# A change to a kernel

A Trainium2 kernel in raw Bass. Each change is traced through the code before it is run; then its result is given, and at the end why.

## The inputs

From the reference program:

~~~python
kernel_name = 'mk_conv_attn_hybrid_d4_conv_nchw128_r4_3234c6'
~~~

The reference program's inputs, by name, type and shape:

~~~text
x: float32 [8, 32, 16, 16]
L0_conv_w_off: float32 [18, 32, 3, 3]
L0_conv_b_off: float32 [18]
L0_conv_w_dcn: float32 [32, 32, 3, 3]
L1_conv_conv_w: float32 [16, 32, 3, 3]
L1_conv_bn1_g: float32 [16]
L1_conv_bn1_b: float32 [16]
L1_conv_bn1_m: float32 [16]
L1_conv_bn1_v: float32 [16]
L1_conv_cg1_w: float32 [1, 16, 1, 1]
L1_conv_cg1_b: float32 [1]
L1_conv_cgbn_g: float32 [1]
L1_conv_cgbn_b: float32 [1]
L1_conv_cgbn_m: float32 [1]
L1_conv_cgbn_v: float32 [1]
L1_conv_cg2_w: float32 [16, 1, 1, 1]
L1_conv_cg2_b: float32 [16]
L1_conv_tau: float32 [8, 1, 1]
L2_attn_ln_w: float32 [32]
L2_attn_ln_b: float32 [32]
L2_attn_w_qkv: float32 [32, 384]
L2_attn_w_out: float32 [128, 32]
L2_attn_b_out: float32 [32]
L2_attn_res_w: float32 [8, 1, 33, 1]
L2_ffn_gate_w: float32 [16, 32]
L2_ffn_gate_b: float32 [16]
L2_ffn_weight1: float32 [16, 33, 128]
L2_ffn_weight2: float32 [16, 129, 32]
L3_attn_v_matrix: float32 [4, 8, 1, 32, 32]
L3_attn_q_matrix: float32 [4, 8, 1, 32, 32]
L3_ffn_ffn_w1: float32 [33, 19, 32, 128]
L3_ffn_ffn_b1: float32 [33, 19, 128]
L3_ffn_ffn_w2: float32 [33, 19, 128, 32]
L3_ffn_ffn_b2: float32 [33, 19, 32]
L3_ffn_wq: float32 [33, 19, 32, 32]
L3_ffn_wk: float32 [33, 19, 32, 32]
L3_ffn_wv: float32 [33, 19, 32, 32]
L3_ffn_wo: float32 [33, 19, 32, 32]
L3_ffn_attn_mask: bool [33, 19]
L3_ffn_ffn_mask: bool [33, 19]
~~~

## The kernel

This version passes the check below. Parts that the changes do not touch are left out, as marked.

~~~python
from contextlib import ExitStack
import numpy as np
import concourse.bass as bass
from concourse import mybir
from concourse.alu_op_type import AluOpType as ALU
F32 = mybir.dt.float32
I32 = mybir.dt.int32
U32 = mybir.dt.uint32
ACT = mybir.ActivationFunctionType
AX = mybir.AxisListType
B, C, HH, WW = 8, 32, 16, 16
N = HH * WW
P = 128
BI, BG, PT = 4, 2, 2
KK = 9
NOFF = 2 * KK
CH = 16
HEADS, DH, LM = 8, 16, 16
PINV = 6
KRES = 33
EXP, HID = 16, 128
LAYERS, LHEADS = 4, 8
# ... lines 23 to 27 left out
LATE = 16 * 10
W32 = {}
_at = 0
for _n, _k in (("off", KK * NOFF), ("dcn", KK * C), ("conv", KK * CH), ("qkv", 3 * P), ("gate", EXP), ("ln", 2),
               ("v", LAYERS * LHEADS * C), ("q", LAYERS * LHEADS * C)):
# ... lines 33 to 47 stand in the diff
ROW_COLS = NOFF + C
TOEP_PAD = 512
# ... lines 50 to 56 stand in the diff
    "l2_sum", "l2_std", "sm2_in", "sm2_exp", "sum_sq", "abs", "cg_act", "gated", "inv_sq", "toT_mm",
    "ct_in", "ct_mm", "ct_ev",
# ... lines 59 to 66 stand in the diff
    "la_g", "la_gev", "la_h", "la_hevA", "la_hevD", "la_qbd", "la_r", "la_w", "la_t", "la_tev",
# ... lines 68 to 79 left out
    def link(self, ins):
        self.n += 1
        ins.then_inc(self.sem, 1)
        self.eng.wait_ge(self.sem, self.n)
    def restart(self):
        self.eng.sem_clear(self.sem)
        self.n = 0
def build(nc, x, cst, w32, par, rows, toep, w_out, moe_w1, moe_w2, moe_b2, am, fm, keys, rec_a, rec_b, out):
    ctx = ExitStack()
    with ctx:
        def sb(name, cols, dt=F32, parts=P):
            return ctx.enter_context(nc.sbuf_tensor(name, [parts, cols], dt))[:, :]
        S = {n: ctx.enter_context(nc.semaphore(n)) for n in SEMS}
        ps = [ctx.enter_context(nc.psum_tensor(f"ps{i}", [P, 512], F32))[:, :] for i in range(8)]
        xC = sb("xC", 512)
        cstb = sb("cstb", CST_COLS)
        w32b = sb("w32b", W32_COLS)
        parb = sb("parb", len(PAR))
# ... lines 98 to 104 left out
        def cst_(n):
            return cstb[:, CST[n][0]:CST[n][1]]
        def w32_(n):
            return w32b[:, W32[n][0]:W32[n][1]]
        def par_(n):
            return parb[:, PAR.index(n):PAR.index(n) + 1]
        def row_(n):
            return rowb[:, ROWS[n][0]:ROWS[n][1]]
        ident, mask4, mask8, iota = cst_("ident"), cst_("mask4"), cst_("mask8"), cst_("iota")
        dft = cst_("dft").rearrange("p (t n) -> p t n", t=PT)
# ... lines 115 to 118 left out
        xn = ar(18856, BG * N)
        offC = ar(19368, BG * N)
        dcn_bd = ar(13312, BI * KK * C).rearrange("p (b n) -> p b n", b=BI)
        xp = sb("xp", BG * 22 * 22).rearrange("p (g y x) -> p g y x", g=BG, y=22)
        off_bd = sb("off_bd", KK * BI * NOFF).rearrange("p (k b o) -> p k b o", k=KK, b=BI)
        conv_bd = sb("conv_bd", KK * BI * CH).rearrange("p (k b o) -> p k b o", k=KK, b=BI)
        gate_bd = sb("gate_bd", BI * EXP).rearrange("p (b o) -> p b o", b=BI)
        cgw = sb("cgw", P)
        base2 = sb("base2", PT * NOFF).rearrange("p (t o) -> p t o", t=PT)
        zeros = sb("zeros", P)
        x1C = sb("x1C", 512)
        small = sb("small", 512)
        T = sb("T", 512)
        t0 = sb("t0", 512)
# ... lines 133 to 140 left out
        SQ = ar(13312, 4096).rearrange("p (c q n) -> p c q n", c=B, q=PT)
        yx = ar(17408, 288).rearrange("p (t b o) -> p t b o", t=PT, b=B)
        Gst = ar(17696, 512).rearrange("p (g t b o) -> p g t b o", g=BG, t=PT, b=BI)
        feat = sb("feat", N)
# ... lines 145 to 151 left out
        gT = ar(19968, 512).rearrange("p (a t n) -> p a t n", a=2, t=PT)
# ... lines 153 to 167 stand in the diff
        probs = sb("probs", N)
# ... lines 169 to 200 left out
        def expand16(compact):
            return compact.unsqueeze(2).to_broadcast([P, compact.shape[1], HEADS, 16])
        def mask8_for(nb):
            return mask8.unsqueeze(1).unsqueeze(3).to_broadcast([P, nb, HEADS, 16])
        def window(buf, g, y0, x0, rows):
            return buf[:, g, y0:y0 + rows, x0:x0 + WW]
        def arr3(a, k):
            return a.rearrange("p (j k) -> p j k", k=k)
# ... lines 209 to 229 left out
        def _(sp):
# ... lines 231 to 238 stand in the diff
            sp.dma_start(toepb, bass.AP(tensor=toep.tensor, offset=0, ap=[[1, P], [TOEP_PAD, HEADS], [1, 384]])
                         ).then_inc(S["late_in"], 16)
            sp.dma_start(woutb, w_out).then_inc(S["late_in"], 16)
            sp.dma_start(w1b.rearrange("d (e h) -> d e h", e=EXP), moe_w1).then_inc(S["late_in"], 16)
            sp.dma_start(w2b.rearrange("h (e o) -> h e o", e=EXP), moe_w2).then_inc(S["late_in"], 16)
# ... lines 244 to 269 left out
            sp.wait_ge(S["op_ev"], 1)
            fetch(None)
            routed(sp, step)
# ... lines 273 to 284 stand in the diff
                m = mask4.unsqueeze(1).unsqueeze(3).to_broadcast([P, k, BI, o])
# ... lines 286 to 291 stand in the diff
            pool.wait_ge(S["par_in"], SMALL)
            nc.gpsimd.tensor_tensor(base2, cst_("base").rearrange("p (t o) -> p t o", t=PT),
# ... lines 294 to 304 stand in the diff
                for g in range(BG):
                    pool.wait_ge(S["dcn_mm"], k * BG + g + 1)
                    nc.gpsimd.tensor_copy(Gst[:, g].rearrange("p t b o -> p (t b) o"),
                                          GS[:, g].rearrange("p t b k o -> p (t b) k o")[:, :, bass.ds(k, 1), :]
# ... lines 309 to 327 stand in the diff
            def stage_residual(bi):
                r4 = res.rearrange("p (t b n) -> p b t n", t=PT, b=BI)
                for t in range(PT):
                    ins = nc.gpsimd.tensor_copy(res_st.rearrange("p (g t) n -> p t g n", g=BG)[:, t],
# ... lines 332 to 365 left out
# ... lines 366 to 379 stand in the diff
                              start=(k == 0), stop=(k == KK - 1))
                last.then_inc(S["off_mm"], 1)
            pe.wait_ge(S["off_ev"], BG)
            for t in range(PT):
                for g in range(BG):
                    c0 = (t * BG + g) * BI * NOFF
                    last = tr(ps[2][:, c0:c0 + BI * NOFF],
                              offC[0:BI * NOFF, g * N + t * P:g * N + t * P + P],
# ... lines 388 to 393 stand in the diff
# ... lines 394 to 396 left out
# ... lines 397 to 405 stand in the diff
                for c in range(g * BI, g * BI + BI):
                    pe.wait_ge(S["prod"], k * B + c + 1)
                    pe.wait_ge(S["s_ev"], k * B + c + 1)
                    for q in range(PT):
                        for t in range(PT):
# ... lines 411 to 423 stand in the diff
                for odd in range(2):
                    k = pair * 2 + odd
                    transposes(k, 1)
                    products(k, 0)
# ... lines 428 to 451 stand in the diff
            pe.wait_ge(S["fft_ev"], FFT_EV["f2"])
# ... lines 453 to 463 stand in the diff
                    last = tr(ps[7][:, (a * PT + t) * P:(a * PT + t + 1) * P],
                              gated[:, a * N + t * P:a * N + t * P + P], ident)
# ... lines 466 to 471 left out
            for n, src in enumerate((outf, gatef)):
# ... lines 473 to 478 stand in the diff
            pe.wait_ge(S["late_in"], LATE)
            wq, wk = (w32_("qkv")[:, P * i:P * i + P] for i in range(2))
            pe.wait_ge(S["pool_bd"], 7)
# ... lines 482 to 508 left out
            for bi in range(BI):
                pe.wait_ge(S["a3T_ev"], bi + 1)
                for g in range(BG):
                    b = 2 * bi + g
                    for t in range(PT):
                        c0 = 512 * bi + (g * PT + t) * P
                        last = mm(ps[2 + b // 4][:, (b % 4) * P:(b % 4) * P + P], a3T[:, c0:c0 + P],
                                  V[:, c0:c0 + P], start=(t == 0), stop=(t == PT - 1))
# ... lines 517 to 531 stand in the diff
                        last = mm(ps[2 * t + h // 4][:, (h % 4) * P:(h % 4) * P + P], toepb[:, h, col:col + P],
# ... lines 533 to 577 stand in the diff
# ... lines 578 to 580 left out
            def transpose_a1(it):
                for bi in range(BI):
                    pe.wait_ge(S["a1_norm"], bi + 1)
                    pe.wait_ge(S["res_ev"], 2 * BI)
                    for j in range(4):
# ... lines 586 to 599 stand in the diff
                pe.wait_ge(S["w2_ev"] if bi < 2 else S["w2_evD"], 1)
                pe.wait_ge(S["a1T_ev"], BI)
# ... lines 602 to 613 left out
            for g in range(BG):
                for t in range(PT):
# ... lines 616 to 621 stand in the diff
            pe.wait_ge(S["pool_bd"], 6)
# ... lines 623 to 628 stand in the diff
# ... lines 629 to 635 left out
# ... lines 636 to 642 stand in the diff
# ... lines 643 to 655 left out
            mm(ps[7][:, 0:C], eo, ident[0:C, 0:C], start=False, stop=True).then_inc(S["eoT_mm"], 1)
            pe.wait_ge(S["eo_bd"], 1)
# ... lines 658 to 663 stand in the diff
                    c0 = (t * B + g * BI) * C
# ... lines 665 to 712 left out
            for t in range(PT):
                for g in range(BG):
                    c0 = (t * B + g * BI) * C
# ... lines 716 to 724 stand in the diff
# ... lines 725 to 776 left out
                with pe.If(ffn != 0):
# ... lines 778 to 789 left out
                    for bi in range(BI):
                        pe.wait_ge(S["f1_ev"], n * BI + bi + 1)
# ... lines 792 to 797 stand in the diff
# ... lines 798 to 800 left out
                    tr(ps[0][0:1, 0:C], hC[0:C, 0:1], ident[0:C, 0:C]).then_inc(S["op_mm"], 1)
# ... lines 802 to 805 left out
        def _(act):
            own = Own(act, S["act_own"])
            af = nc.scalar.activation
            def half_of(a, half):
                return a[:, 4 * half:4 * half + 4].rearrange("p b h m -> p (b h m)")
# ... lines 811 to 813 left out
# ... lines 814 to 821 stand in the diff
# ... lines 822 to 827 left out
            for t in range(PT):
# ... lines 829 to 831 left out
                af(v, v, ACT.Relu, bias=1.0, scale=-1.0).then_inc(S["hat"], 1)
            act.sem_inc(S["s_ev"], BI)
            def tap(k):
                for c in range(B):
                    act.wait_ge(S["tr"], k * B + B + c + 1)
# ... lines 837 to 847 stand in the diff
            af(F2, ps[3], ACT.Copy).then_inc(S["fft_ev"], 1)
            act.wait_ge(S["fft_mm"], FFT_MM["cg"])
            own.link(af(cg, ps[6][:, 0:N], ACT.Gelu, bias=small[:, 15:16], scale=small[:, 14:15]))
            af(cg, cg, ACT.Sigmoid, bias=par_("cg2_b"), scale=par_("cg2_w")).then_inc(S["cg_act"], 1)
# ... lines 852 to 884 left out
            for bi in range(BI):
                act.wait_ge(S["a3T_mm"], bi + 1)
                af(a3T[:, 512 * bi:512 * bi + 512], ps[4 + bi], ACT.Copy).then_inc(S["a3T_ev"], 1)
# ... lines 888 to 930 stand in the diff
            af(lnC, ps[0], ACT.Copy).then_inc(S["ao_ev"], 1)
# ... lines 932 to 994 left out
        def _(dve):
# ... lines 996 to 1023 left out
# ... lines 1024 to 1034 stand in the diff
            link(ts_(small[:, 8:9], par_("bn_v"), 1e-5, None, ALU.add))
            ts_(small[:, 9:10], par_("cgbn_v"), 1e-5, None, ALU.add).then_inc(S["var"], 1)
# ... lines 1037 to 1062 left out
            def tap(k):
                for c in range(B):
                    dve.wait_ge(S["tr"], k * B + c + 1)
                    hy = hat[:, :, c, bass.ds(k, 1), 0, :].rearrange("p t k q -> p t (k q)")
                    hx = hat[:, :, c, bass.ds(k, 1), 1, :].rearrange("p t k q -> p t (k q)")
# ... lines 1068 to 1079 stand in the diff
            link(v_.tensor_tensor_reduce(scr, F2, F2, 1.0, 0.0, ALU.mult, ALU.add, sm[:, 16:17]))
# ... lines 1081 to 1153 left out
            dve.wait_ge(S["a2_exp"], 1)
# ... lines 1155 to 1161 stand in the diff
            link(tt_(mr, mask8.unsqueeze(1).to_broadcast([P, B, HEADS]),
                     small[:, 96:104].unsqueeze(2).to_broadcast([P, B, HEADS]), ALU.mult))
            for n in range(2):
                ins = tt_(w3_bd[:, 4 * n:4 * n + 4], ps[2 + n].rearrange("p (b h e) -> p b h e", b=4, h=HEADS),
                          mr[:, 4 * n:4 * n + 4].unsqueeze(3).to_broadcast([P, 4, HEADS, DH]), ALU.mult)
                if n:
# ... lines 1168 to 1223 stand in the diff
            dve.wait_ge(S["res_ev"], 2 * BI)
# ... lines 1225 to 1227 left out
                tt_(v, v, ps[4 + bi], ALU.add).then_inc(S["oT_ev"], 1)
# ... lines 1229 to 1235 stand in the diff
            link(ts_(probs, ps[2][:, 0:N], par_("gate_b"), None, ALU.add))
            v_.tensor_reduce(small[:, 105:106], probs, AX.X, ALU.max, negate=True).then_inc(S["lg_max"], 1)
# ... lines 1238 to 1373 left out
def constants():
    c = np.zeros((P, CST_COLS), np.float32)
    p = np.arange(P)
    def put(n, a):
        c[:, CST[n][0]:CST[n][1]] = a.reshape(P, -1)
# ... lines 1379 to 1393 left out
    ang = (np.outer(n // 16, n // 16) + np.outer(n % 16, n % 16)) % 16 * (2 * np.pi / 16)
# ... lines 1395 to 1401 stand in the diff
# ... lines 1402 to 1443 left out
~~~

## The check

Each version is built for the chip and then run in the instruction-level simulator with its race detector on. The run must end, and the outputs must be finite and agree with the reference within bounds. A version can fail by a data race, a semaphore race, a deadlock, NaN or inf, wrong values, a read of memory that it has not written, or a refusal by the build. The simulator fills memory that was never written with NaN and refuses most reads of bytes that still belong to an earlier tile.

## Change 1, to the kernel above

~~~diff
--- before.py
+++ after.py
@@ -33,15 +33,15 @@
     W32[_n] = (_at, _at + _k)
     _at += _k
 W32_COLS = _at
-W32_EARLY = W32["conv"][1]
+W32_OFF, W32_EARLY = W32["off"][1], W32["conv"][1]
 CST = {}
 _at = 0
-for _n, _k in (("ident", P), ("flip", P), ("mask4", BI), ("mask8", HEADS), ("base", PT * NOFF),
-               ("eye32", C), ("iota", 16), ("rep16", P), ("mask16", P), ("swap", P), ("dft", 2 * 3 * N), ("eye16", 16)):
+for _n, _k in (("ident", P), ("mask4", BI), ("base", PT * NOFF), ("iota", 16), ("flip", P), ("mask8", HEADS),
+               ("eye32", C), ("rep16", P), ("mask16", P), ("swap", P), ("dft", 2 * 3 * N)):
     CST[_n] = (_at, _at + _k)
     _at += _k
 CST_COLS = _at
-CST_EARLY = CST["dft"][0]
+CST_EARLY = CST["iota"][1]
 PAR = ("bn_g", "bn_b", "bn_m", "bn_v", "cg2_w", "cg2_b", "cg1_w", "cg1_b", "cgbn_g", "cgbn_b", "cgbn_m",
        "cgbn_v", "tau", "gate_b")
 ROWS = {"b_off": (0, NOFF), "b_out": (NOFF, NOFF + C)}
@@ -50,7 +50,7 @@
 REC_A = HID + 4 * C + 1
 REC_B = C + 1
 SEMS = (
-    "x_in", "cst_in", "w32_in", "par_in", "late_in",
+    "x_in", "cst_in", "w32_in", "taps_in", "par_in", "late_in",
     "pool_zero", "pool_bd", "var", "std", "xn", "off_mm", "off_ev", "g_mm", "g_ev", "g_evD", "diff", "hat",
     "prod", "tr", "s_ev", "gst", "dcn_mm", "x1_ready",
     "conv_mm", "bn_ready", "feat", "fft_mm", "fft_ev", "swap_mm",
@@ -59,8 +59,7 @@
     "qk_mm", "q_ev", "k_ev", "pool_in", "lk_mm", "lk_ev", "ql_bd", "kl_bd", "v_mm", "v_ev", "sim2_mm",
     "sim3_mm", "a3_max", "a3_exp", "a3T_mm", "a3T_ev", "w3_mm", "w3_ev", "sim1_mm", "a1_sub", "a1_exp",
     "a1_norm", "a1_sum", "a1T_mm", "a1T_ev", "res_mm", "res_ev", "a2_sub", "a2_exp", "x_bd", "xT_mm", "xT_ev",
-    "xc_mm", "xc_ev", "y0_mm", "w0_set", "v_new", "vq", "y_bd", "t_sum",
-    "cr_in", "cr_max", "pi_mm", "t_ready", "w2_mm", "w2_ev", "w2_evD",
+    "cr_in", "cr_max", "z_new", "zT_new", "pi_mm", "y_ev", "t_ready", "w2_mm", "w2_ev", "w2_evD",
     "oT_mm", "oT_ev", "ao_mm", "ao_ev",
     "lg_mm", "lg_max", "lg_exp", "topk", "mT_mm", "mT_ev", "pl_mm", "pl_ev", "hid_mm", "hid_ev", "hidT_ev", "eo_mm",
     "eo_ev", "eoT_mm", "eo_bd", "moe_mm",
@@ -153,15 +152,14 @@
         cg = sb("cg", N)
         qT, kT, V, a1, a1T, a3, a3T, res, oT = (ar(2048 * i, 2048) for i in range(9))
         toepb = sb("toepb", HEADS * 384).rearrange("p (h n) -> p h n", h=HEADS)
-        ql_bd, kl_bd, bdXT, bdX, bdY, w3_bd = (
+        ql_bd, kl_bd, bdXT, bdz, bdzT, w3_bd = (
             sb(n, 1024).rearrange("p (b h m) -> p b h m", b=B, h=HEADS)
-            for n in ("ql_bd", "kl_bd", "bdXT", "bdX", "bdY", "w3_bd"))
-        bdZ = bdX
+            for n in ("ql_bd", "kl_bd", "bdXT", "bdz", "bdzT", "w3_bd"))
         res_st = scr.rearrange("p (j n) -> p j n", j=BG * PT)
-        w2_bd = kT[:, 0:1024].rearrange("p (b h m) -> p b h m", b=B, h=HEADS)
+        bdy, bdt, w2_bd = (a.rearrange("p (b h m) -> p b h m", b=B, h=HEADS)
+                           for a in (a3[:, 0:1024], a3[:, 1024:2048], kT[:, 0:1024]))
         ql, kl, XM = (sb(n, P).rearrange("p (b m) -> p b m", b=B) for n in ("ql", "kl", "XM"))
-        pU1, pU2, pV, pVq = (a3[:, 256 * i:256 * i + 256].rearrange("p (b m) -> p b m", b=B) for i in range(4))
-        XTc = a3[:, 1024:1024 + P].rearrange("p (b m) -> p b m", b=B)
+        eye7, eye15, eye13 = (sb(n, P) for n in ("eye7", "eye15", "eye13"))
         xpool = sb("xpool", BG * LM)
         xpool_bd = sb("xpool_bd", P)
         qkv_bd = ar(16384, 3 * BI * P).rearrange("p (w b n) -> p w b n", w=3, b=BI)
@@ -231,8 +229,10 @@
             sp.dma_start(xC.rearrange("p (g n) -> p g n", g=BG),
                          x.rearrange("(g b) c n -> (b c) g n", g=BG)).then_inc(S["x_in"], 16)
             sp.dma_start(cstb[:, 0:CST_EARLY], cst[:, 0:CST_EARLY]).then_inc(S["cst_in"], 16)
+            sp.dma_start(parb, par.unsqueeze(0).to_broadcast([B, CH, len(PAR)])).then_inc(S["par_in"], 16)
             sp.dma_start(rowb, rows.partition_broadcast(P)).then_inc(S["par_in"], 16)
-            sp.dma_start(parb, par.unsqueeze(0).to_broadcast([B, CH, len(PAR)])).then_inc(S["par_in"], 16)
+            sp.wait_ge(S["w32_in"], 16)
+            sp.wait_ge(S["taps_in"], 16)
             sp.dma_start(cstb[:, CST_EARLY:CST_COLS], cst[:, CST_EARLY:CST_COLS]).then_inc(S["late_in"], 16)
             sp.dma_start(w32b[:, W32_EARLY:W32_COLS], w32[:, W32_EARLY:W32_COLS].unsqueeze(0)
                          .to_broadcast([BI, C, W32_COLS - W32_EARLY])).then_inc(S["late_in"], 16)
@@ -273,12 +273,13 @@
             sp.wait_ge(S["out_st"], 16)
         @block.gpsimd
         def _(pool):
+            nc.gpsimd.memset(T, 1.0).then_inc(S["pool_zero"], 1)
             nc.gpsimd.memset(xnp, 0.0).then_inc(S["pool_zero"], 1)
             nc.gpsimd.memset(zeros, 0.0).then_inc(S["pool_zero"], 1)
             nc.gpsimd.memset(xp, 0.0).then_inc(S["pool_zero"], 1)
-            pool.wait_ge(S["pool_zero"], 3)
+            pool.wait_ge(S["pool_zero"], 4)
             nc.gpsimd.memset(pooled[C:C + 1, :], 1.0).then_inc(S["pool_zero"], 1)
-            pool.wait_ge(S["pool_zero"], 4)
+            pool.wait_ge(S["pool_zero"], 5)
             pool.wait_ge(S["cst_in"], 16)
             pool.wait_ge(S["w32_in"], 16)
             def bd4(dst, src, k, o):
@@ -286,6 +287,7 @@
                 s = src.rearrange("p (k o) -> p k o", k=k).unsqueeze(2).to_broadcast([P, k, BI, o])
                 return nc.gpsimd.tensor_tensor(dst, s, m, ALU.mult)
             bd4(off_bd, w32_("off"), KK, NOFF).then_inc(S["pool_bd"], 1)
+            pool.wait_ge(S["taps_in"], 16)
             nc.gpsimd.tensor_tensor(dcn_bd, w32_("dcn").unsqueeze(1).to_broadcast([P, BI, KK * C]),
                                     mask4.unsqueeze(2).to_broadcast([P, BI, KK * C]), ALU.mult
                                     ).then_inc(S["pool_bd"], 1)
@@ -294,11 +296,6 @@
                                     row_("b_off").unsqueeze(1).to_broadcast([P, PT, NOFF]),
                                     ALU.add).then_inc(S["pool_bd"], 1)
             bd4(conv_bd, w32_("conv"), KK, CH).then_inc(S["pool_bd"], 1)
-            nc.gpsimd.tensor_scalar(cgw, cst_("mask16"), par_("cg1_w"), None, ALU.mult).then_inc(S["pool_bd"], 1)
-            pool.wait_ge(S["late_in"], LATE)
-            nc.gpsimd.tensor_tensor(gate_bd, w32_("gate").unsqueeze(1).to_broadcast([P, BI, EXP]),
-                                    mask4.unsqueeze(2).to_broadcast([P, BI, EXP]), ALU.mult
-                                    ).then_inc(S["pool_bd"], 1)
             pool.wait_ge(S["g_ev"], PT * BI)
             pool.wait_ge(S["g_evD"], PT * BI)
             def tap(k):
@@ -309,19 +306,18 @@
                                           .rearrange("p a k o -> p a (k o)")).then_inc(S["gst"], 1)
             each_tap(pool, tap)
             pool.wait_ge(S["late_in"], LATE)
-            pool.wait_ge(S["dcn_mm"], (KK + 2) * BG)
+            nc.gpsimd.tensor_scalar(cgw, cst_("mask16"), par_("cg1_w"), None, ALU.mult).then_inc(S["pool_bd"], 1)
+            nc.gpsimd.tensor_tensor(gate_bd, w32_("gate").unsqueeze(1).to_broadcast([P, BI, EXP]),
+                                    mask4.unsqueeze(2).to_broadcast([P, BI, EXP]), ALU.mult
+                                    ).then_inc(S["pool_bd"], 1)
+            pool.wait_ge(S["dcn_mm"], (KK + 1) * BG)
+            pool.wait_ge(S["x1_ready"], 2 * BG)
             nc.gpsimd.tensor_tensor(qkv_bd, w32_("qkv").rearrange("p (w n) -> p w n", w=3).unsqueeze(2)
                                     .to_broadcast([P, 3, BI, P]),
                                     mask4.unsqueeze(1).unsqueeze(3).to_broadcast([P, 3, BI, P]), ALU.mult
                                     ).then_inc(S["pool_bd"], 1)
             pool.wait_ge(S["lk_ev"], 1)
             nc.gpsimd.tensor_tensor(ql_bd, expand16(ql), mask8_for(B), ALU.mult).then_inc(S["ql_bd"], 1)
-            pool.wait_ge(S["ct_in"], 1)
-            nc.gpsimd.tensor_tensor(T, T, t0, ALU.add).then_inc(S["t_sum"], 1)
-            pool.wait_ge(S["t_sum"], 1)
-            nc.gpsimd.tensor_tensor(T.rearrange("p (j k) -> p j k", k=C), T.rearrange("p (j k) -> p j k", k=C),
-                                    row_("b_out").unsqueeze(1).to_broadcast([P, 16, C]), ALU.add
-                                    ).then_inc(S["t_sum"], 1)
             pool.wait_ge(S["cr_in"], 1)
             nc.gpsimd.partition_all_reduce(small[:, 32:34], small[:, 16:18], P, bass.bass_isa.ReduceOp.max
                                            ).then_inc(S["cr_max"], 1)
@@ -366,14 +362,21 @@
         def _(pe):
             mm = nc.tensor.matmul
             tr = nc.tensor.transpose
+            def keep_busy(count, lhs=None, rhs=None):
+                for _ in range(count):
+                    mm(ps[7], ident if lhs is None else lhs, xC if rhs is None else rhs,
+                       start=True, stop=True)
             def to_C(src, bank, n):
                 for g in range(BG):
                     for t in range(PT):
                         c0 = (t * B + g * BI) * C
                         last = tr(ps[bank][:, (g * PT + t) * P:(g * PT + t + 1) * P], src[:, c0:c0 + P], ident)
                 last.then_inc(n, 1)
-            pe.wait_ge(S["xn"], 2 * BG)
+            pe.wait_ge(S["pool_zero"], 1)
+            keep_busy(3, T[:, 0:P], T)
+            pe.wait_ge(S["xn"], BG)
             pe.wait_ge(S["pool_bd"], 1)
+            pe.wait_ge(S["cst_in"], 16)
             for g in range(BG):
                 for k in range(KK):
                     last = mm(ps[g][0:BI * NOFF, 0:N], off_bd[:, k, :, :], window(xnp, g, k // 3, k % 3, 16),
@@ -388,6 +391,7 @@
                               ident[0:BI * NOFF, 0:BI * NOFF])
             last.then_inc(S["off_mm"], 1)
             pe.wait_ge(S["pool_bd"], 2)
+            pe.wait_ge(S["xn"], 2 * BG)
             for r in range(BG * PT):
                 for bi in range(BI):
                     if 0 < r <= PT:
@@ -397,9 +401,10 @@
                     mm(ps[4 + bi][:, 0:KK * C], xn[:, r * P:r * P + P], dcn_bd[:, bi, :],
                        start=True, stop=True).then_inc(S["g_mm"], 1)
             pe.wait_ge(S["g_evD"], PT * BI)
-            pe.wait_ge(S["pool_zero"], 2)
+            pe.wait_ge(S["pool_zero"], 3)
             for g in range(BG):
                 mm(ps[4 + g][:, 0:N], zeros, xn[:, 0:N], start=True, stop=False)
+            keep_busy(4)
             pe.sem_inc(S["dcn_mm"], BG)
             pe.sem_inc(S["tr"], B)
             def transposes(k, g):
@@ -411,13 +416,14 @@
                             last = tr(ps[c % BI][:, (q * PT + t) * P:(q * PT + t + 1) * P],
                                       ST[:, c, t, q * 8:q * 8 + 8, :], ident)
                     last.then_inc(S["tr"], 1)
-            def products(k, g):
+            def products(k, g, last_one=False):
                 pe.wait_ge(S["gst"], k * BG + g + 1)
                 pe.wait_ge(S["s_ev"], k * B + (g + 2) * BI)
                 for q in range(PT):
                     for bi in range(BI):
                         last = mm(ps[4 + g][32 * bi:32 * bi + 32, 0:N], Gst[:, g, q, bi, :],
-                                  SQ[:, g * BI + bi, q, :], start=False, stop=False, skip_group_check=True)
+                                  SQ[:, g * BI + bi, q, :], start=False, stop=last_one and q == PT - 1,
+                                  skip_group_check=not last_one)
                 last.then_inc(S["dcn_mm"], 1)
             transposes(0, 0)
             with pe.Fori(0, (KK - 1) // 2) as pair:
@@ -428,24 +434,24 @@
                     transposes(k + 1, 0)
                     products(k, 1)
             transposes(KK - 1, 1)
-            products(KK - 1, 0)
-            products(KK - 1, 1)
-            for g in range(BG):
-                mm(ps[4 + g][:, 0:N], zeros, xn[:, 0:N], start=False, stop=True).then_inc(S["dcn_mm"], 1)
+            products(KK - 1, 0, True)
+            products(KK - 1, 1, True)
+            keep_busy(3)
             pe.wait_ge(S["x1_ready"], BG)
             pe.wait_ge(S["pool_bd"], 4)
-            for g in range(BG):
-                for k in range(KK):
-                    last = mm(ps[g][64 * g:64 * g + 64, 0:N], conv_bd[:, k, :, :],
-                              window(xp, g, 3 * (k // 3), 3 * (k % 3), 16), start=(k == 0), stop=(k == KK - 1))
-                last.then_inc(S["conv_mm"], 1)
-            pe.wait_ge(S["feat"], BG)
+            for k in range(KK):
+                for g in range(BG):
+                    last = mm(ps[0][64 * g:64 * g + 64, 0:N], conv_bd[:, k, :, :],
+                              window(xp, g, 3 * (k // 3), 3 * (k % 3), 16), start=(k == 0), stop=(k == KK - 1),
+                              skip_group_check=True)
+            last.then_inc(S["conv_mm"], 1)
+            pe.wait_ge(S["feat"], 1)
             for t in range(PT):
                 last = tr(ps[2][:, t * P:t * P + P], feat[:, t * P:t * P + P], ident)
             last.then_inc(S["fft_mm"], 1)
+            pe.wait_ge(S["late_in"], LATE)
             mm(ps[5][:, 0:N], cst_("swap"), feat, start=True, stop=True).then_inc(S["swap_mm"], 1)
             pe.wait_ge(S["fft_ev"], FFT_EV["featT"])
-            pe.wait_ge(S["late_in"], LATE)
             for t in range(PT):
                 last = mm(ps[3], featT[:, t, :], dft[:, t, 0:2 * N], start=(t == 0), stop=(t == PT - 1))
             last.then_inc(S["fft_mm"], 1)
@@ -453,11 +459,13 @@
             pe.wait_ge(S["pool_bd"], 5)
             mm(ps[6][:, 0:N], cgw, F2[:, 0:N], start=True, stop=True).then_inc(S["fft_mm"], 1)
             mm(ps[4], cst_("swap"), F2, start=True, stop=True).then_inc(S["swap_mm"], 1)
+            pe.wait_ge(S["x1_ready"], 2 * BG)
             for g in range(BG):
                 for t in range(PT):
                     last = tr(ps[0][:, (t * BG + g) * P:(t * BG + g + 1) * P],
                               x1C[:, g * N + t * P:g * N + t * P + P], ident)
             last.then_inc(S["toT_mm"], 1)
+            keep_busy(4)
             pe.wait_ge(S["gated"], 2)
             for a in range(2):
                 for t in range(PT):
@@ -473,6 +481,7 @@
                 for t in range(PT):
                     last = tr(ps[1][:, (n * PT + t) * P:(n * PT + t + 1) * P], src[:, t * P:t * P + P], ident)
             last.then_inc(S["toT_mm"], 1)
+            keep_busy(7)
             pe.wait_ge(S["ct_in"], 1)
             to_C(ln_b, 0, S["ct_mm"])
             pe.wait_ge(S["ct_ev"], 1)
@@ -517,15 +526,20 @@
             last.then_inc(S["w3_mm"], 1)
             pe.wait_ge(S["x_bd"], 1)
             for b in range(B):
-                last = tr(ps[b // 4][:, (b % 4) * P:(b % 4) * P + P], bdX[:, b, :, :], ident)
+                last = tr(ps[b // 4][:, (b % 4) * P:(b % 4) * P + P], bdz[:, b, :, :], ident)
             last.then_inc(S["xT_mm"], 1)
-            mm(ps[4][:, P:2 * P], cst_("mask16"), XM.rearrange("p b m -> p (b m)"), start=True, stop=True)
-            for b in range(B):
-                last = mm(ps[4][:, 16 * b:16 * b + 16], bdX[:, b, :, :], cst_("eye16"), start=True, stop=True)
-            last.then_inc(S["xc_mm"], 1)
+            for bi in range(BI):
+                for g in range(BG):
+                    for t in range(PT):
+                        c0 = 512 * bi + g * N + t * P
+                        last = mm(ps[4 + bi][:, (g * PT + t) * P:(g * PT + t + 1) * P], qT[:, c0:c0 + P],
+                                  kl_bd[:, 2 * bi + g, :, :], start=True, stop=True)
+                last.then_inc(S["sim1_mm"], 1)
             pe.wait_ge(S["late_in"], LATE)
+            pe.wait_ge(S["w3_ev"], 1)
+            pe.wait_ge(S["xT_ev"], 2)
             Vb = V.rearrange("p (b t n) -> p b t n", b=B, t=PT)
-            def residual(t):
+            for t in range(PT):
                 for h in range(HEADS):
                     for s in range(PT):
                         col = (1 - t + s) * P
@@ -533,45 +547,36 @@
                                   Vb[:, :, s, h * DH:h * DH + DH], start=(s == 0), stop=(s == PT - 1))
                     if h % 4 == 3:
                         last.then_inc(S["res_mm"], 1)
-            pe.wait_ge(S["xT_ev"], 2)
-            residual(0)
-            pe.wait_ge(S["xc_ev"], 1)
-            for b in range(B):
-                last = mm(ps[7][:, 16 * b:16 * b + 16], bdXT[:, b, :, :], XTc[:, b, :], start=True, stop=True)
-            last.then_inc(S["y0_mm"], 1)
-            for bi in range(BI):
-                if bi == BI - 1:
-                    pe.wait_ge(S["v_new"], 1)
-                for g in range(BG):
-                    for t in range(PT):
-                        c0 = 512 * bi + g * N + t * P
-                        last = mm(ps[4 + bi][:, (g * PT + t) * P:(g * PT + t + 1) * P], qT[:, c0:c0 + P],
-                                  kl_bd[:, 2 * bi + g, :, :], start=True, stop=True)
-                last.then_inc(S["sim1_mm"], 1)
-            pe.wait_ge(S["w3_ev"], 1)
-            residual(1)
             pe.wait_ge(S["res_ev"], 2)
-            def product(bank, half, rhs, lo):
+            pe.wait_ge(S["a1_sub"], BI)
+            def product(bank, half, lhs, rhs):
                 for j in range(4):
                     b = half * 4 + j
-                    last = mm(ps[bank + half][:, 32 * j + lo:32 * j + 32], bdY[:, b, :, :], rhs[:, b, lo:32],
+                    last = mm(ps[bank + half][:, j * P:j * P + P], lhs[:, b, :, :], rhs[:, b, :, :],
                               start=True, stop=True)
                 last.then_inc(S["pi_mm"], 1)
-            def pinv_step(it, before_first, before_second, lo):
-                before_first(it)
+            def pinv_step(it, meanwhile, last_one):
                 for half in range(2):
-                    pe.wait_ge(S["y_bd"], it * 2 + 1 + half)
-                    pe.wait_ge(S["vq"], it * 2 + 1 + half)
-                    product(0, half, pVq, lo)
-                before_second(it)
+                    pe.wait_ge(S["z_new"], it * 2 + 1 + half)
+                    product(0, half, bdXT, bdz)
+                meanwhile(it)
                 for half in range(2):
-                    pe.wait_ge(S["t_ready"], it * 4 + 1 + half)
-                    product(2, half, pU1, lo)
+                    pe.wait_ge(S["t_ready"], it * 6 + 1 + half)
+                    pe.wait_ge(S["y_ev"], it * 2 + 1 + half)
+                    product(2, half, bdy, bdt)
                 for half in range(2):
-                    pe.wait_ge(S["t_ready"], it * 4 + 3 + half)
-                    product(0, half, pU2, lo)
-            def nothing(it):
-                pass
+                    pe.wait_ge(S["t_ready"], it * 6 + 3 + half)
+                    product(0, half, bdy, bdt)
+                if not last_one:
+                    for half in range(2):
+                        pe.wait_ge(S["t_ready"], it * 6 + 5 + half)
+                        pe.wait_ge(S["zT_new"], it * 2 + 1 + half)
+                        product(6, half, bdzT, bdt)
+                for half in range(2):
+                    if last_one:
+                        pe.wait_ge(S["t_ready"], it * 6 + 5 + half)
+                        pe.wait_ge(S["zT_new"], it * 2 + 1 + half)
+                    product(2, half, bdt, bdzT)
             def turn_residual(it):
                 pe.wait_ge(S["gst"], it + KK * BG)
                 pe.wait_ge(S["res_ev"], it + 3)
@@ -586,14 +591,13 @@
                         last = tr(ps[4 + bi][:, j * P:j * P + P], a1[:, 512 * bi + j * P:512 * bi + j * P + P],
                                   ident)
                     last.then_inc(S["a1T_mm"], 1)
-            pinv_step(0, nothing, lambda it: pe.wait_ge(S["res_ev"], 4), 0)
-            pe.wait_ge(S["a1_sub"], BI)
+            pinv_step(0, lambda it: pe.wait_ge(S["res_ev"], 4), False)
             with pe.Fori(1, PINV - 1) as it:
-                pinv_step(it, turn_residual, nothing, 0)
-            pinv_step(PINV - 1, transpose_a1, nothing, 16)
+                pinv_step(it, turn_residual, False)
+            pinv_step(PINV - 1, transpose_a1, True)
+            pe.wait_ge(S["zT_new"], 2 * PINV + 2)
             for b in range(B):
-                pe.wait_ge(S["y_bd"], 2 * PINV + 1 + b // 4)
-                last = mm(ps[b // 4][:, (b % 4) * P:(b % 4) * P + P], bdZ[:, b, :, :], w3_bd[:, b, :, :],
+                last = mm(ps[b // 4][:, (b % 4) * P:(b % 4) * P + P], bdzT[:, b, :, :], w3_bd[:, b, :, :],
                           start=True, stop=True)
             last.then_inc(S["w2_mm"], 1)
             for bi in range(BI):
@@ -616,6 +620,7 @@
                     last = tr(ps[1][:, (t * BG + g) * P:(t * BG + g + 1) * P],
                               lnC[:, g * N + t * P:g * N + t * P + P], ident)
             last.then_inc(S["ao_mm"], 1)
+            keep_busy(5)
             pe.wait_ge(S["ct_in"], 2)
             to_C(t0, 3, S["ct_mm"])
             pe.wait_ge(S["ct_ev"], 2)
@@ -623,6 +628,7 @@
             for g in range(BG):
                 last = mm(ps[2][64 * g:64 * g + 64, 0:N], gate_bd, lnC[:, g * N:g * N + N], start=True, stop=True)
             last.then_inc(S["lg_mm"], 1)
+            keep_busy(4)
             pe.wait_ge(S["topk"], 1)
             for t in range(PT):
                 last = tr(ps[3][:, t * P:t * P + P], probs[:, t * P:t * P + P], ident)
@@ -636,7 +642,7 @@
             last.then_inc(S["pl_mm"], 1)
             pe.wait_ge(S["pl_ev"], 1)
             pe.wait_ge(S["late_in"], LATE)
-            pe.wait_ge(S["pool_zero"], 4)
+            pe.wait_ge(S["pool_zero"], 5)
             for e in range(EXP):
                 q, c = e % 4, e // 4
                 last = mm(ps[5][32 * q:32 * q + B, HID * c:HID * c + HID], pooled[:, B * e:B * e + B],
@@ -658,6 +664,7 @@
             for t in range(PT):
                 last = mm(ps[0][:, t * N:t * N + N], probs[:, t * P:t * P + P], eo_bd, start=True, stop=True)
             last.then_inc(S["moe_mm"], 1)
+            keep_busy(5)
             pe.wait_ge(S["ct_in"], 3)
             for g in range(BG):
                 for t in range(PT):
@@ -716,9 +723,11 @@
                     last = mm(ps[0][:, c0:c0 + P], ZC[:, g * N + t * P:g * N + t * P + P],
                               m_la[:, g * P:g * P + P], start=True, stop=True)
             last.then_inc(S["la_zm"], 1)
+            keep_busy(5)
             pe.wait_ge(S["ct_in"], 4)
             to_C(ln_b, 1, S["ct_mm"])
             to_C(T, 0, S["ct_mm"])
+            keep_busy(8)
             pe.wait_ge(S["ct_ev"], 4)
             pe.wait_ge(S["op_ev"], 1)
             def step(n, k):
@@ -792,6 +801,7 @@
                         last = mm(ps[1][32 * bi:32 * bi + 32, :], w2c[:, 0:C], f1[:, 512 * bi:512 * bi + 512],
                                   start=True, stop=True)
                     last.then_inc(S["f2mm"], 1)
+                    keep_busy(3)
                 with pe.Else():
                     pe.sem_inc(S["f1_mm"], BI)
                     pe.sem_inc(S["f2mm"], 1)
@@ -814,8 +824,10 @@
             def evac_C(bank, dst, n):
                 act.wait_ge(S["ct_mm"], n)
                 af(dst, ps[bank], ACT.Copy).then_inc(S["ct_ev"], 1)
-            act.dma_start(w32b[:, 0:W32_EARLY], w32[:, 0:W32_EARLY].unsqueeze(0)
-                          .to_broadcast([BI, C, W32_EARLY])).then_inc(S["w32_in"], 16)
+            act.dma_start(w32b[:, 0:W32_OFF], w32[:, 0:W32_OFF].unsqueeze(0)
+                          .to_broadcast([BI, C, W32_OFF])).then_inc(S["w32_in"], 16)
+            act.dma_start(w32b[:, W32_OFF:W32_EARLY], w32[:, W32_OFF:W32_EARLY].unsqueeze(0)
+                          .to_broadcast([BI, C, W32_EARLY - W32_OFF])).then_inc(S["taps_in"], 16)
             act.wait_ge(S["var"], 1)
             af(small[:, 4:6], small[:, 2:4], ACT.Sqrt).then_inc(S["std"], 1)
             act.wait_ge(S["var"], 2)
@@ -837,11 +849,8 @@
                     act.wait_ge(S["dcn_mm"], k * BG + c // BI + 1)
                     af(SQ[:, c].rearrange("p q n -> p (q n)"), ps[c % BI], ACT.Copy).then_inc(S["s_ev"], 1)
             each_tap(act, tap)
-            for g in range(BG):
-                act.wait_ge(S["conv_mm"], g + 1)
-                hh = slice(64 * g, 64 * g + 64)
-                af(feat[hh, :], ps[g][hh, 0:N], ACT.Gelu, bias=small[hh, 13:14], scale=small[hh, 12:13]
-                   ).then_inc(S["feat"], 1)
+            act.wait_ge(S["conv_mm"], 1)
+            af(feat, ps[0][:, 0:N], ACT.Gelu, bias=small[:, 13:14], scale=small[:, 12:13]).then_inc(S["feat"], 1)
             act.wait_ge(S["fft_mm"], FFT_MM["featT"])
             af(featT.rearrange("p t n -> p (t n)"), ps[2][:, 0:PT * P], ACT.Copy).then_inc(S["fft_ev"], 1)
             act.wait_ge(S["fft_mm"], FFT_MM["f2"])
@@ -888,43 +897,51 @@
             act.wait_ge(S["xT_mm"], 1)
             for half in range(2):
                 af(half_of(bdXT, half), ps[half], ACT.Copy).then_inc(S["xT_ev"], 1)
-            act.wait_ge(S["cr_in"], 2)
-            af(pV[:, :, 16:32], XM, ACT.Copy, scale=small[:, 34:35]).then_inc(S["w0_set"], 1)
             rr4 = res.rearrange("p (t b h e) -> p t h b e", t=PT, b=B, h=HEADS)
             def residual(n):
                 act.wait_ge(S["res_mm"], n + 1)
                 af(rr4[:, n // 2, 4 * (n % 2):4 * (n % 2) + 4],
                    ps[n].rearrange("p (h b e) -> p h b e", h=4, b=B), ACT.Copy).then_inc(S["res_ev"], 1)
-            def scale_state(half):
-                h = slice(4 * half, 4 * half + 4)
-                af(pVq[:, h, :], pV[:, h, :], ACT.Copy, scale=0.25).then_inc(S["vq"], 1)
-            residual(0)
-            residual(1)
-            act.wait_ge(S["w0_set"], 1)
-            act.wait_ge(S["v_new"], 1)
-            for half in range(2):
-                scale_state(half)
             for bi in range(BI):
                 act.wait_ge(S["a1_sub"], bi + 1)
                 v = a1[:, 512 * bi:512 * bi + 512]
                 af(v, v, ACT.Exp).then_inc(S["a1_exp"], 1)
-            residual(2)
+                if bi == 1:
+                    act.wait_ge(S["cr_in"], 2)
+                    c = small[:, 34:35]
+                    for half in range(2):
+                        af(half_of(bdzT, half), half_of(bdz, half), ACT.Copy, scale=c).then_inc(S["zT_new"], 1)
+                        act.wait_ge(S["zT_new"], half + 1)
+                        af(half_of(bdz, half), half_of(bdXT, half), ACT.Copy, scale=c).then_inc(S["z_new"], 1)
+                    for n in range(3):
+                        residual(n)
             residual(3)
-            def pinv_step(it, before_scaling):
-                before_scaling(it)
+            def pinv_step(it, meanwhile, last_one):
+                done = it * 10
                 for half in range(2):
-                    act.wait_ge(S["v_new"], it * 2 + 2 + half)
-                    scale_state(half)
+                    act.wait_ge(S["t_ready"], it * 6 + 1 + half)
+                    af(half_of(bdy, half), ps[half], ACT.Copy).then_inc(S["y_ev"], 1)
+                meanwhile(it)
+                if not last_one:
+                    for half in range(2):
+                        act.wait_ge(S["pi_mm"], done + 7 + half)
+                        af(half_of(bdz, half), ps[6 + half], ACT.Copy).then_inc(S["z_new"], 1)
+                    done += 2
+                for half in range(2):
+                    act.wait_ge(S["pi_mm"], done + 7 + half)
+                    af(half_of(bdzT, half), ps[2 + half], ACT.Copy).then_inc(S["zT_new"], 1)
             def residual_turned(it):
                 act.wait_ge(S["res_mm"], it + 4)
                 af(oT.rearrange("p (b n) -> p b n", b=BI)[:, bass.ds(it - 1, 1), :], ps[4].unsqueeze(1),
                    ACT.Copy).then_inc(S["res_ev"], 1)
-            pinv_step(0, lambda it: None)
+            def a1_transposed(it):
+                for bi in range(BI):
+                    act.wait_ge(S["a1T_mm"], bi + 1)
+                    af(a1T[:, 512 * bi:512 * bi + 512], ps[4 + bi], ACT.Copy).then_inc(S["a1T_ev"], 1)
+            pinv_step(0, lambda it: None, False)
             with act.Fori(1, PINV - 1) as it:
-                pinv_step(it, residual_turned)
-            for bi in range(BI):
-                act.wait_ge(S["a1T_mm"], bi + 1)
-                af(a1T[:, 512 * bi:512 * bi + 512], ps[4 + bi], ACT.Copy).then_inc(S["a1T_ev"], 1)
+                pinv_step(it, residual_turned, False)
+            pinv_step(PINV - 1, a1_transposed, True)
             act.wait_ge(S["w2_mm"], 1)
             af(half_of(w2_bd, 0), ps[0], ACT.Copy).then_inc(S["w2_ev"], 1)
             act.wait_ge(S["ao_mm"], 1)
@@ -1024,11 +1041,13 @@
             ts_(small[:, 2:4], mv[:, :, 1], 1e-5, None, ALU.add).then_inc(S["var"], 1)
             dve.wait_ge(S["std"], 1)
             link(v_.reciprocal(small[:, 4:6], small[:, 4:6]))
-            dve.wait_ge(S["pool_zero"], 1)
+            dve.wait_ge(S["pool_zero"], 2)
             for g in range(BG):
                 src = xC[:, g * N:g * N + N]
                 ts_(xnp[:, g, 1:17, 1:17], src.rearrange("p (y x) -> p y x", y=HH), mv[:, g, 0:1],
                     small[:, 4 + g:5 + g], ALU.subtract, ALU.mult).then_inc(S["xn"], 1)
+            for g in range(BG):
+                src = xC[:, g * N:g * N + N]
                 ts_(xn[:, g * N:g * N + N], src, mv[:, g, 0:1], small[:, 4 + g:5 + g], ALU.subtract, ALU.mult
                     ).then_inc(S["xn"], 1)
             dve.wait_ge(S["par_in"], SMALL)
@@ -1068,12 +1087,15 @@
                     tt_(ST[:, c], hy.unsqueeze(3).to_broadcast([P, PT, 16, 16]),
                         hx.unsqueeze(2).to_broadcast([P, PT, 16, 16]), ALU.mult).then_inc(S["prod"], 1)
             each_tap(dve, tap)
-            dve.wait_ge(S["dcn_mm"], (KK + 2) * BG)
+            image = lambda a: a.rearrange("p (y x) -> p y x", y=HH)
+            dve.wait_ge(S["pool_zero"], 4)
             for g in range(BG):
-                link(tt_(x1C[:, g * N:g * N + N], xC[:, g * N:g * N + N], ps[4 + g][:, 0:N], ALU.add))
-                dve.wait_ge(S["pool_zero"], 3)
-                v_.tensor_copy(xp[:, g, 3:19, 3:19], x1C[:, g * N:g * N + N].rearrange("p (y x) -> p y x", y=HH)
-                               ).then_inc(S["x1_ready"], 1)
+                dve.wait_ge(S["dcn_mm"], KK * BG + 1 + g)
+                tt_(xp[:, g, 3:19, 3:19], image(xC[:, g * N:g * N + N]), image(ps[4 + g][:, 0:N]), ALU.add
+                    ).then_inc(S["x1_ready"], 1)
+            for g in range(BG):
+                dve.wait_ge(S["x1_ready"], g + 1)
+                v_.tensor_copy(image(x1C[:, g * N:g * N + N]), xp[:, g, 3:19, 3:19]).then_inc(S["x1_ready"], 1)
             Fp, fp = ps[4], ps[5][:, 0:N]
             dve.wait_ge(S["fft_ev"], FFT_EV["f2"])
             sm = small
@@ -1155,7 +1177,7 @@
             link(v_.tensor_reduce(sm8, XM, AX.X, ALU.add))
             link(v_.reciprocal(sm8, sm8))
             link(tt_(XM, XM, bc8(sm8), ALU.mult))
-            tt_(bdX, expand16(XM), mask8_for(B), ALU.mult).then_inc(S["x_bd"], 1)
+            tt_(bdz, expand16(XM), mask8_for(B), ALU.mult).then_inc(S["x_bd"], 1)
             dve.wait_ge(S["w3_mm"], 1)
             link(v_.reciprocal(small[:, 96:104], small[:, 88:96]))
             mr = small[:, 128:192].rearrange("p (b h) -> p b h", b=B)
@@ -1168,56 +1190,46 @@
                     ins.then_inc(S["w3_ev"], 1)
                 else:
                     link(ins)
+            dve.wait_ge(S["xT_ev"], 2)
             link(v_.tensor_reduce(mx, XM, AX.X, ALU.add, apply_absolute_value=True))
-            link(v_.tensor_reduce(small[:, 16:17], mx, AX.X, ALU.max))
-            dve.wait_ge(S["xc_mm"], 1)
-            v_.tensor_reduce(small[:, 17:18], ps[4][:, P:2 * P], AX.X, ALU.max).then_inc(S["cr_in"], 1)
-            v_.tensor_copy(flat(XTc), ps[4][:, 0:P]).then_inc(S["xc_ev"], 1)
-            dve.wait_ge(S["cr_max"], 1)
-            link(tt_(small[:, 34:35], small[:, 32:33], small[:, 33:34], ALU.mult))
-            v_.reciprocal(small[:, 34:35], small[:, 34:35]).then_inc(S["cr_in"], 1)
-            dve.wait_ge(S["cr_in"], 2)
-            def spread(dst, cols, half):
-                h = slice(4 * half, 4 * half + 4)
-                tt_(dst[:, h], pV[:, h, cols].unsqueeze(2).to_broadcast([P, 4, HEADS, 16]), mask8_for(4), ALU.mult
-                    ).then_inc(S["y_bd"], 1)
-            dve.wait_ge(S["y0_mm"], 1)
-            ts_(pV[:, :, 0:16], ps[7][:, 0:P].rearrange("p (b m) -> p b m", b=B), small[:, 34:35], None, ALU.mult
-                ).then_inc(S["v_new"], 1)
-            dve.wait_ge(S["v_new"], 1)
-            for half in range(2):
-                spread(bdY, slice(0, 16), half)
+            link(v_.tensor_reduce(sm8, bdXT.rearrange("p b h m -> p b (h m)"), AX.X, ALU.add,
+                                  apply_absolute_value=True))
+            v_.tensor_reduce(small[:, 16:18], small[:, 108:124].rearrange("p (a b) -> p a b", a=2), AX.X, ALU.max
+                             ).then_inc(S["cr_in"], 1)
             mx1 = small[:, 384:512]
-            def a1_sums(bi):
-                dve.wait_ge(S["a1_exp"], bi + 1)
-                r = small[:, 256 + 32 * bi:288 + 32 * bi]
-                link(v_.tensor_reduce(r, arr3(a1[:, 512 * bi:512 * bi + 512], 16), AX.X, ALU.add))
-                v_.reciprocal(r, r).then_inc(S["a1_sum"], 1)
-            for bi in range(BI):
+            for bi in range(BI):
+                if bi == 1:
+                    dve.wait_ge(S["cr_max"], 1)
+                    link(tt_(small[:, 34:35], small[:, 32:33], small[:, 33:34], ALU.mult))
+                    v_.reciprocal(small[:, 34:35], small[:, 34:35]).then_inc(S["cr_in"], 1)
                 dve.wait_ge(S["sim1_mm"], bi + 1)
                 m = mx1[:, 32 * bi:32 * bi + 32]
                 link(v_.tensor_reduce(m, arr3(ps[4 + bi], 16), AX.X, ALU.max))
                 tt_(arr3(a1[:, 512 * bi:512 * bi + 512], 16), arr3(ps[4 + bi], 16),
                     m.unsqueeze(2).to_broadcast([P, 32, 16]), ALU.subtract).then_inc(S["a1_sub"], 1)
-                if bi:
-                    a1_sums(bi - 1)
-            def pinv_step(it, dst, lo):
-                for n, (k, u) in enumerate(((7.0, pU1), (15.0, pU2), (13.0, pV))):
+            for e, k in ((eye7, 7.0), (eye15, 15.0), (eye13, 3.25)):
+                ins = ts_(e, ident, k, None, ALU.mult)
+            link(ins)
+            def pinv_step(it):
+                for n, (k, eye) in enumerate(((-1.0, eye7), (-1.0, eye15), (-0.25, eye13))):
                     for half in range(2):
-                        h = slice(4 * half, 4 * half + 4)
-                        dve.wait_ge(S["pi_mm"], it * 6 + 1 + 2 * n + half)
-                        stt(u[:, h, lo:32], pVq[:, h, lo:32], k,
-                            ps[2 * (n % 2) + half][:, 0:P].rearrange("p (b m) -> p b m", b=4)[:, :, lo:32],
-                            ALU.mult, ALU.subtract).then_inc(S["t_ready" if n < 2 else "v_new"], 1)
-                        if n == 2:
-                            dve.wait_ge(S["v_new"], it * 2 + 2 + half)
-                            spread(dst, slice(lo, lo + 16), half)
-            pinv_step(0, bdY, 0)
-            a1_sums(BI - 1)
+                        dve.wait_ge(S["pi_mm"], it * 10 + 1 + 2 * n + half)
+                        stt(bdt[:, 4 * half:4 * half + 4].rearrange("p b h m -> p b (h m)"),
+                            ps[2 * (n % 2) + half].rearrange("p (b m) -> p b m", b=4), k,
+                            eye.unsqueeze(1).to_broadcast([P, 4, P]), ALU.mult, ALU.add
+                            ).then_inc(S["t_ready"], 1)
+            pinv_step(0)
+            for bi in range(BI):
+                dve.wait_ge(S["a1_exp"], bi + 1)
+                r = small[:, 256 + 32 * bi:288 + 32 * bi]
+                link(v_.tensor_reduce(r, arr3(a1[:, 512 * bi:512 * bi + 512], 16), AX.X, ALU.add))
+                v_.reciprocal(r, r).then_inc(S["a1_sum"], 1)
+            link(tt_(T, T, t0, ALU.add))
+            link(tt_(arr3(T, C), arr3(T, C), row_("b_out").unsqueeze(1).to_broadcast([P, 16, C]), ALU.add))
             own.restart()
-            with dve.Fori(1, PINV - 1) as it:
-                pinv_step(it, bdY, 0)
-            pinv_step(PINV - 1, bdZ, 16)
+            with dve.Fori(1, PINV) as it:
+                pinv_step(it)
+            own.restart()
             dve.wait_ge(S["w2_mm"], 1)
             v_.tensor_copy(w2_bd[:, 4:8], ps[1].rearrange("p (b h e) -> p b h e", b=4, h=HEADS)
                            ).then_inc(S["w2_evD"], 1)
@@ -1229,7 +1241,6 @@
             dve.wait_ge(S["ao_mm"], 1)
             link(v_.memset(ps[5], 0.0))
             dve.wait_ge(S["ao_mm"], 2)
-            dve.wait_ge(S["t_sum"], 2)
             link(tt_(T, T, ps[1], ALU.add))
             layernorm(T, t0, 1e-5, 3).then_inc(S["ct_in"], 1)
             dve.wait_ge(S["lg_mm"], 1)
@@ -1395,7 +1406,6 @@
     co, si = np.cos(ang), np.sin(ang)
     d = np.concatenate([co, -si, -co], 1).reshape(PT, P, 3 * N).transpose(1, 0, 2)
     put("dft", d)
-    put("eye16", p[:, None] % 16 == np.arange(16))
     return c
 def kernel(x, **w):
     from concourse import bacc
~~~

### Trace

1. The diff in order.
- `W32_OFF` is added, and `CST` is reordered so the early part ends at `iota`. `eye16` is dropped.
- `SEMS` gains `taps_in`, `z_new`, `zT_new`, `y_ev`, and loses the old pinv names and `t_sum`.
- Buffers: `bdz`, `bdzT`; `bdy`, `bdt` over `a3`; `eye7/15/13`.
- SP: the two par DMAs swap, and waits come before the late loads.
- Pool: `memset(T, 1.0)` comes first, `pool_zero` shifts by one, `cgw` and `gate_bd` move after the taps, the `T` sums go.
- PE: `keep_busy` writes ps[7]; `products` closes its own groups; the conv uses ps[0] only; sim1, residual and pinv are rewritten.
- ACT: split weight DMA, one `feat` op, new pinv evacuation.
- DVE: `xnp` before `xn`, `xp` before `x1C`, new pinv, `T` sums.

2. `pool_zero`. Increments in Pool order are T 1, xnp 2, zeros 3, xp 4, pooled 5. Printed waits: PE 1 before reading T, DVE 2 before `xnp`, PE 3 before `zeros`, DVE 4 before `xp`, PE 5 before `pooled`. Each names its own buffer.

3. Is a late constant read early? Pool's early work reads `mask4`, `base`, `w32_("off")`, then dcn and conv after `taps_in`. `cgw` (mask16) and `gate_bd` follow `late_in`. `pool_bd` keeps its order: off 1, dcn 2, base2 3, conv 4, cgw 5, gate 6, qkv 7. PE waits `late_in` before `swap`. DVE reads `mask8` for `bdz` long after `fft_ev` "f2", which descends from that PE wait. The number of late DMAs is unchanged, so 160 still stands.

4. `xn`. Values 1, 2 are the two `xnp` halves and 3, 4 the `xn` halves. PE waits 2 before the offset conv and 4 before reading `xn`. Closed.

5. Does `keep_busy` disturb a bank-7 reader? The first call has T only and an unused bank. The second follows the g_mm rounds: PE waits `g_evD` at 8, its full count. Which engine evacuates which round is partly left out; the `0 < r <= PT` branch fits ACT first and DVE last. At the call right after the taps nothing still reads bank 7. The call after the `outf` transposes comes after work that needs bank 7's gated transposes evacuated. The call after `moe_mm` follows `eo_bd`, which consumed ps[7]. The FFN call follows `f1_ev` for all four bi. The la-stage readers are left out. `xC` is ordered through `xn`, and `ident` through `cst_in`.

6. dcn accumulation. `dcn_mm` starts at 2; products give k=0: 3, 4; k=4: 11, 12; k=8: 19, 20. DVE waits 19 for ps[4] and 20 for ps[5]; Pool waits 20. The closing zero matmuls are gone. Is a group left open? At k=8, q=1 each bi issues `stop=True` on its own 32 partitions, so four quadrants are closed. The Trainium skill's PSUM page says `last_mm` behaves like flag 0 and bits are per quadrant and column, so data is unaffected. The group checker sees start=False on quadrants opened by the full-width start; nothing printed contradicts that.

7. Conv into ps[0]. g=0 writes partitions 0–63 and g=1 writes 64–127, interleaved. By that same page, zero regions are bank × quadrant, so neither `start` clears the other. The last reader of bank 0 was the `SQ` evacuation; products(8,1) waited `s_ev` 76, the complete 4+72. `conv_mm` comes after both halves, and `feat` reaches 1 once, which PE waits.

8. `x1_ready`: `xp` gives 1, 2, and the `x1C` copies give 3, 4. The DVE copies wait g+1. PE waits 2 before conv, so both PSUM reads are done before ps[5] is rewritten, and waits 4 before transposing `x1C`. Pool waits 4 before `qkv_bd`. Later DVE users pass links.

9. Entry to pinv. `bdz` holds X and is transposed into banks 0, 1; ACT writes `bdXT`, `xT_ev` 2. sim1 fills banks 4–7. Residual t=0 takes banks 0, 1 after `xT_ev` 2; t=1 takes 2, 3 after `w3_ev`. Is c circularly awaited? DVE posts `cr_in` 1, `a1_sub` 1, then waits `cr_max` from Pool, then posts `cr_in` 2 and `a1_sub` 2. ACT needs those in the same order. ACT reads `bdz` into `bdzT`, waits `zT_new`, then overwrites `bdz` with c·XT. No cycle. `small[:, 108:124]` must be `mx` and `sm8`; their definitions are left out, but the shapes of 8+8 fit.

10. Algebra. product is lhs.T@rhs. bdXT.T@bdz = XZ = Y. bdt = 7I−Y, then bdy.T@bdt. Is the transpose wrong? Z0=cX^T makes Y=cXX^T, and every later Y is a polynomial in XX^T, hence symmetric. Next come 15I−…, then 3.25I−0.25·…. Z=(bdzT).T@T, and Z^T=T.T@bdzT. w2=bdzT.T@w3=Z·w3. Both forms derive from `bdzT` each trip, so they do not drift apart.

11. Counts, it=0: pi 1,2 (banks 0,1); 3,4 (2,3); 5,6 (0,1); 7,8 (6,7); 9,10 (2,3). DVE waits 1+2n+half; ACT waits 7,8 for z and 9,10 for zT. it=3: 31..40, z_new waited 7,8, zT_new 7,8, t_ready 19..24. it=5: pi 51..56, then 57,58; ACT uses done+7+half=57,58. z_new ends at 2+10=12, needed 12. zT_new ends at 14, needed 14. DVE covers 1..5 by `Fori(1, PINV)`.

12. Pinv hazards. ps[half] is read by DVE, then by ACT after `t_ready`, so the two never collide; PE waits `t_ready` and `y_ev` for both halves before rewriting bank 0. Does the next trip's product into banks 2, 3 overrun the zT evacuation? It waits the new `y_ev`, which ACT issues after that evacuation in its strict FIFO. Banks 6, 7 at it=0 are free by `a1_sub` 4; at later trips by `z_new`. `bdt` is rewritten only after the reading product's pi count. At it=0, banks 0, 1 wait `res_ev` 2, and banks 2, 3 wait `res_ev` 4.

13. Turned residual: it=1 waits `res_ev` 4, it=4 waits 7; ACT posts 5..8. `transpose_a1` waits 8; its banks 6, 7 were released by z_new 12. `bdy/bdt` over `a3`: `a3` was transposed and consumed before w3.

14. `T` sums on DVE: T and t0 belong to DVE there, and both steps are linked before `restart`. The second `restart` has no pending increment. New space is three 512-byte rows less 64 bytes; the full total cannot be formed.

15. No fault was met. The riskiest access is DVE reading ps[4] at `dcn_mm` 19 after per-quadrant stops, closed by `stop=last_one and q == PT - 1` and the increment on the last product. Remaining doubt lies in the group checker and in left-out bank-7 readers. The forecast is that the version passes.

Verdict before the run: it passes the check (chance of passing: 80 in 100).

### Result

The version passed the check. It also gave the right result on a Trainium2 chip.

## Why change 1 passed

A near version failed with a data race:

~~~text
RaceCondition: Single-core race (core 0)
READ(cstb) without proper synchronization with prior op WRITE(cstb) that updates late_in to 16, but this READ only waited on late_in >= 0. The prior op is SDMA packets on HWDGE queue of SP (qSPDynamicHW) engines 0,1,2,3,4,5,6,7,8,9,10,11,12,13,14,15 (#4 on engine 0).
Prior Instruction I-58 :  SP DMACopy wait:S[taps_in]>=16 out=[dt.float32@cstb_set+184:[[2272, 128], [1, 2088]]] in=[dt.float32@cst_set+184:[[2272, 128], [1, 2088]]] queue=qSPDynamicHW mode=Copy oob_is_err=True cce_op=AluOpType.bypass single_packet=False ant_dge_precooked=True  update:S[late_in]+=16
[cut]
~~~

From that version to this one:

~~~diff
--- before.py
+++ after.py
@@ -365,5 +365,5 @@
             def keep_busy(count, lhs=None, rhs=None):
                 for _ in range(count):
-                    mm(ps[7], ident if lhs is None else lhs, cstb[:, 0:512] if rhs is None else rhs,
+                    mm(ps[7], ident if lhs is None else lhs, xC if rhs is None else rhs,
                        start=True, stop=True)
             def to_C(src, bank, n):
@@ -424,5 +424,5 @@
                         last = mm(ps[4 + g][32 * bi:32 * bi + 32, 0:N], Gst[:, g, q, bi, :],
                                   SQ[:, g * BI + bi, q, :], start=False, stop=last_one and q == PT - 1,
-                                  skip_group_check=True)
+                                  skip_group_check=not last_one)
                 last.then_inc(S["dcn_mm"], 1)
             transposes(0, 0)
@@ -450,7 +450,7 @@
                 last = tr(ps[2][:, t * P:t * P + P], feat[:, t * P:t * P + P], ident)
             last.then_inc(S["fft_mm"], 1)
+            pe.wait_ge(S["late_in"], LATE)
             mm(ps[5][:, 0:N], cst_("swap"), feat, start=True, stop=True).then_inc(S["swap_mm"], 1)
             pe.wait_ge(S["fft_ev"], FFT_EV["featT"])
-            pe.wait_ge(S["late_in"], LATE)
             for t in range(PT):
                 last = mm(ps[3], featT[:, t, :], dft[:, t, 0:2 * N], start=(t == 0), stop=(t == PT - 1))
~~~

The easiest place to break is a read of `cstb` at or beyond column 184 before `late_in` reaches 160. `CST_EARLY = CST["iota"][1]` is 128+4+36+16 = 184. The message shows the late SP DMA writing the other 2088 of 2272 columns, in flight until its semaphore is met.

In the near version `keep_busy` defaulted to `cstb[:, 0:512]`, so columns 184 to 511 of each filler operand came from that DMA. `cst_in` covers only columns 0 to 183. The first default call, `keep_busy(4)` before the taps, has no `late_in` wait on PE; it is the likely reader, since the message is cut before naming one. The near version also read `cst_("swap")`, columns 608 to 735, ahead of `pe.wait_ge(S["late_in"], LATE)`: a second candidate, not separately shown by the run.

This version reads `xC`, loaded under `x_in` and ordered before PE by `xn`, with `ident` in columns 0 to 127 after `pe.wait_ge(S["cst_in"], 16)`. The first call uses only `T`, after `pool_zero` 1. `swap` now follows the wait for 160.

The deciding rule comes from the message: a read must wait for the DMA that wrote its bytes. The Trainium skill's page "DMA: Bandwidth & Descriptors" likewise makes only the full completion count proof of landed data.

The trace in hindsight. The forecast was right. Step 5 decided it with "`xC` is ordered through `xn`, and `ident` through `cst_in`", and step 3 with the PE wait before `swap`. Together they close both reads the near version got wrong, though step 15 ranked the `ps[4]` read as riskiest instead.

One detail of step 9 is false: ACT does not need the posts "in the same order". DVE posts `cr_in` 2 before `a1_sub` 2, while ACT waits for `a1_sub` 2 first and then for `cr_in` 2. Neither DVE post waits for anything that ACT does behind those two waits, so the finding of no cycle stands. The recounts hold: `dcn_mm` 19 and 20, `s_ev` 76, `z_new` 12, `zT_new` 14, `late_in` 160.

Step 5 rested on left-out readers of bank 7 and on a guess at which engine evacuates each round. Step 9 guessed the columns behind `mx` and `sm8`, and step 14 formed no space total. The pass settles these for the check, and the group-checker doubt too.

To carry over. When filler matmuls are added and a constant load is split into early and late parts, compare every column range read, fillers' default operands included, with the split point and with the semaphore waited on before it.
